# A change to a kernel

A Trainium2 kernel in Tile. Each change is traced through the code before it is run; then its result is given, and at the end why.

## The inputs

The reference program's inputs, by name, type and shape:

~~~text
x: float32 [16, 128, 1024]
ctx_4096: float32 [16, 128, 1024]
mask_SxS2_bk0: bool [128, 128]
L0_xattn_w_q: float32 [1024, 1024]
L0_xattn_w_k: float32 [256, 1024]
L0_xattn_w_v: float32 [256, 1024]
L0_xattn_w_out: float32 [1024, 1024]
L0_ffn_w12: float32 [2048, 1024]
L0_ffn_b12: float32 [2048]
L0_ffn_w3: float32 [1024, 1024]
L0_ffn_b3: float32 [1024]
~~~

## The kernel

This version passes the check below.

~~~python
from collections import deque
from contextlib import ExitStack
import concourse.bass as bass
import concourse.tile as tile
from concourse import mybir
from concourse.bass import ds, ts
from concourse.masks import make_identity
from concourse._compat import with_exitstack
F32 = mybir.dt.float32
U8 = mybir.dt.uint8
AF = mybir.ActivationFunctionType
ALU = mybir.AluOpType
AX = mybir.AxisListType
PSUM = bass.MemoryType.PSUM
P = 128
D = 1024
KC = D // P
HC = KC // 2
B = 16
S = 128
G = 8
GH = 2
GL = 4
HPG = 4
DH = 32
KV = G * DH
BLK = 4
NBLK = B // BLK
TOK = BLK * S
QSCALE = 1.0 / DH**0.5
FMIN = -3.4028234663852886e38
EPS = 1e-5
M = 1024
NSLOT = 22
NTMP = 13
class Stream:
    def __init__(self):
        self.work, self.debt = deque(), 0.0
    def add(self, *gens):
        self.work.extend(gens)
    def run(self, cost):
        self.debt += cost
        while self.work and self.debt > 0:
            try:
                self.debt -= next(self.work[0])
            except StopIteration:
                self.work.popleft()
        if not self.work:
            self.debt = 0.0
    def finish(self):
        while self.work:
            self.run(1e9)
@with_exitstack
def xattn_ffn_kernel(
    ctx: ExitStack,
    tc: tile.TileContext,
    x: bass.AP,
    xT: bass.AP,
    ctxT: bass.AP,
    mask: bass.AP,
    wkv: bass.AP,
    wq: bass.AP,
    wo: bass.AP,
    w12: bass.AP,
    b12: bass.AP,
    w3: bass.AP,
    b3: bass.AP,
    out: bass.AP,
):
    nc = tc.nc
    ctx.enter_context(tc.manual_schedule(engines={mybir.EngineType.PE}))
    const = ctx.enter_context(tc.tile_pool(name="const", bufs=1))
    slots = ctx.enter_context(tc.tile_pool(name="slots", bufs=NSLOT))
    temps = ctx.enter_context(tc.tile_pool(name="temps", bufs=NTMP))
    small = ctx.enter_context(tc.tile_pool(name="small", bufs=8))
    ps_s = ctx.enter_context(tc.tile_pool(name="ps_s", bufs=4, space=PSUM))
    ps_g = ctx.enter_context(tc.tile_pool(name="ps_g", bufs=4, space=PSUM))
    def slot(shape, name):
        return slots.tile([P, *shape], F32, tag="slot", name=name)
    def temp(shape, name):
        return temps.tile([P, *shape], F32, tag="tmp", name=name)
    def bank(name, pool=ps_g):
        return pool.tile([P, 512], F32, tag="ps", name=name)
    ident = const.tile([P, P], F32, tag="ident", name="ident")
    make_identity(nc, ident)
    fmin = const.tile([P, 1], F32, tag="fmin", name="fmin")
    nc.gpsimd.memset(fmin, FMIN)
    eps = const.tile([P, 1], F32, tag="eps", name="eps")
    nc.gpsimd.memset(eps, EPS)
    drop = const.tile([P, S], U8, tag="drop", name="drop")
    b12_sb = const.tile([P, 2 * KC], F32, tag="b12", name="b12_sb")
    def load(src, shape, name):
        t = slot(shape, name)
        nc.sync.dma_start(t, src)
        return t
    def chain(ps, pairs, cost=0.87, start=True, stop=True):
        for i, (lhsT, rhs) in enumerate(pairs):
            nc.tensor.matmul(
                ps, lhsT, rhs, start=start and i == 0, stop=stop and i == len(pairs) - 1,
                skip_group_check=True,
            )
            yield cost
    def mean_var(xt, dst, name):
        st = small.tile([P, 2, nc.vector.BN_STATS_DIM], F32, tag="st", name=f"st_{name}")
        for h in range(2):
            nc.vector.bn_stats(st[:, h, :], xt[:, ts(h, 512)])
        mv = small.tile([P, 2], F32, tag="mv", name=f"mv_{name}")
        nc.vector.bn_aggr(mv, st)
        nc.vector.tensor_copy(dst, mv)
    def inv_std(mr):
        nc.scalar.activation(mr[:, 1, :], mr[:, 1, :], AF.Sqrt, bias=eps)
        nc.vector.reciprocal(mr[:, 1, :], mr[:, 1, :])
    def weight_sums(Bs, name, eng):
        (B11, B12), (B21, B22) = Bs
        T1, T2, T4 = (slot([HC, 512], f"{name}_T{i}") for i in (1, 2, 4))
        eng.tensor_sub(T1, B12, B11)
        eng.tensor_sub(T2, B22, T1)
        eng.tensor_sub(B12, B22, B12)
        eng.tensor_sub(T4, B21, T2)
        return {1: B11, 2: B21, 3: B22, 4: T4, 5: T1, 6: T2, 7: B12}
    def left_sums(As, name, eng):
        (A11, A12), (A21, A22) = As
        Sm = slot([4, HC, P], f"{name}_S")
        S1, S2, S3, S4 = (Sm[:, i] for i in range(4))
        eng.tensor_add(S1, A21, A22)
        eng.tensor_sub(S2, S1, A11)
        eng.tensor_sub(S3, A11, A21)
        eng.tensor_sub(S4, A12, S2)
        return {1: A11, 2: A12, 3: S4, 4: A22, 5: S1, 6: S2, 7: S3}
    def product(A, R, i):
        return [(A[i][:, c, :], R[i][:, c, :]) for c in range(HC)]
    def seven(A, R, name, pool, done):
        b1 = bank(f"{name}_b1", pool)
        yield from chain(b1, product(A, R, 1), stop=False)
        p1 = temp([512], f"{name}_p1")
        nc.scalar.copy(p1, b1)
        b6 = bank(f"{name}_b6", pool)
        yield from chain(b6, product(A, R, 6))
        u1 = temp([512], f"{name}_u1")
        nc.vector.tensor_add(u1, b6, p1)
        b5 = bank(f"{name}_b5", pool)
        yield from chain(b5, product(A, R, 5), stop=False)
        u3 = temp([512], f"{name}_u3")
        nc.vector.tensor_add(u3, b5, u1)
        yield from chain(b1, product(A, R, 2), start=False)
        done((0, 0), None, b1)
        b7 = bank(f"{name}_b7", pool)
        yield from chain(b7, product(A, R, 7), stop=False)
        done((1, 1), u3, b7)
        yield from chain(b5, product(A, R, 3), start=False)
        done((0, 1), u1, b5)
        yield from chain(b7, product(A, R, 4), start=False)
        done((1, 0), u1, b7)
    blocks = [{} for _ in range(NBLK)]
    def load_ctx(b):
        blocks[b]["ctx"] = [load(ctxT[b, h], [HC, TOK], f"ctx_{b}_{h}") for h in range(2)]
    def load_x(b):
        blk = blocks[b]
        blk["xs"] = [load(x[ds(4 * b + 2 * i, 2)].rearrange("t p d -> p t d"), [2, D], f"xs_{b}_{i}") for i in range(2)]
        blk["xT"] = [load(xT[b, h], [HC, TOK], f"xT_{b}_{h}") for h in range(2)]
        blk["mr"] = small.tile([P, 2, BLK], F32, tag="mra", name=f"mr_a{b}")
    def stats(b, t):
        blk = blocks[b]
        mean_var(blk["xs"][t // 2][:, t % 2, :], blk["mr"][:, :, t], f"a{b}_{t}")
    def spread(b):
        blk = blocks[b]
        mr = blk["mr"]
        inv_std(mr)
        there = tc.dram_tile([2, BLK, P], F32, name=f"mr_dram_{b}")
        nc.sync.dma_start(there.rearrange("k t p -> p k t"), mr)
        blk["mrb"] = []
        for k in range(2):
            t = temp([TOK], f"mrb_{b}_{k}")
            nc.sync.dma_start(t, there[k].rearrange("t p -> (t p)").partition_broadcast(P))
            blk["mrb"].append(t)
    def spread_by_PE(b):
        blk = blocks[b]
        mr = blk["mr"]
        inv_std(mr)
        n = 2 * BLK
        pt = bank(f"mrt_{b}")
        nc.tensor.transpose(pt[:n, :P], mr.rearrange("p k t -> p (k t)"), ident)
        rows = temp([P], f"rows_{b}")[:n]
        nc.vector.tensor_copy(rows, pt[:n, :P])
        pick = slot([n, P], "pick")[:n]
        nc.vector.tensor_copy(pick, ident[:n, :n].unsqueeze(2).to_broadcast([n, n, P]))
        blk["mrb"] = []
        for k in range(2):
            ps = bank(f"mrp_{b}_{k}")
            for t in range(BLK):
                nc.tensor.matmul(ps[:, ts(t, P)], pick[:, k * BLK + t, :], rows, start=True, stop=True)
            tt = temp([TOK], f"mrb_{b}_{k}")
            nc.scalar.copy(tt, ps)
            blk["mrb"].append(tt)
    def norm(b, k):
        blk = blocks[b]
        t = blk["xT"][k // HC][:, k % HC, :]
        nc.vector.tensor_sub(t, t, blk["mrb"][0])
        nc.vector.tensor_mul(t, t, blk["mrb"][1])
    def key_value(b):
        blk = blocks[b]
        kv = slot([2, 2, TOK], f"kv_{b}")
        blk["KT"], blk["V"] = kv[:, 0], kv[:, 1].rearrange("p a (t v) -> p (a t) v", t=2)
    def key_pair(b, c, k):
        return wkv_sb[k // HC][:, k % HC, ts(c, P)], blocks[b]["ctx"][k // HC][:, k % HC, :]
    def value_pair(b, t, k):
        return blocks[b]["ctx"][k // HC][:, k % HC, ts(t, S)], wkv_sb[k // HC][:, k % HC, KV:]
    def put_keys(b, c, ps):
        nc.scalar.activation(blocks[b]["KT"][:, c, :], ps, AF.Copy, scale=QSCALE)
    def put_values(b, t, ps):
        nc.vector.tensor_copy(blocks[b]["V"][:, t, :], ps[:, :KV])
    def keys(b):
        key_value(b)
        for c in range(GH):
            ps = bank(f"pk_{b}_{c}")
            yield from chain(ps, [key_pair(b, c, k) for k in range(KC)])
            put_keys(b, c, ps)
            norm(b, c)
        for t in range(BLK):
            ps = bank(f"pv_{b}_{t}")
            yield from chain(ps[:, :KV], [value_pair(b, t, k) for k in range(KC)], cost=0.48)
            put_values(b, t, ps)
            norm(b, 2 + t)
        norm(b, 6)
        norm(b, 7)
    def first_keys():
        key_value(0)
        pk = [bank(f"pk_0_{c}") for c in range(GH)]
        pv = [bank(f"pv_0_{t}", ps_s) for t in range(BLK)]
        for k in range(KC):
            ends = {"start": k == 0, "stop": k == KC - 1}
            for c in range(GH):
                nc.tensor.matmul(pk[c], *key_pair(0, c, k), **ends)
            for t in range(BLK):
                nc.tensor.matmul(pv[t][:, :KV], *value_pair(0, t, k), **ends)
        for c in range(GH):
            put_keys(0, c, pk[c])
        for t in range(BLK):
            put_values(0, t, pv[t])
    def query_pair(b, c, k):
        return wq_sb[c // HC][k // HC][:, k % HC, ts(c % HC, P)], blocks[b]["xT"][k // HC][:, k % HC, :]
    def put_queries(b, c, ps):
        nc.scalar.copy(blocks[b]["QT"][c // HPG][:, c % HPG, :], ps)
    def queries(b):
        blk = blocks[b]
        blk["QT"] = []
        for c in range(KC):
            if c % HPG == 0:
                blk["QT"].append(slot([HPG, TOK], f"QT_{b}_{c // HPG}"))
            if b + 1 < NBLK:
                if c == 1:
                    load_x(b + 1)
                if 2 <= c < 6:
                    stats(b + 1, c - 2)
                if c == 6:
                    spread(b + 1)
            if b == 0 and c < HPG:
                if c == 0:
                    pq = [bank(f"pq_0_{i}", ps_s) for i in range(HPG)]
                    for k in range(KC):
                        norm(0, k)
                        for i in range(HPG):
                            nc.tensor.matmul(pq[i], *query_pair(0, i, k), start=k == 0, stop=k == KC - 1)
                            yield 0.87
                put_queries(b, c, pq[c])
                continue
            ps = bank(f"pq_{b}_{c}")
            yield from chain(ps, [query_pair(b, c, k) for k in range(KC)])
            put_queries(b, c, ps)
    OT, spilled = {}, {}
    def scores(b, bt, gh):
        blk = blocks[b]
        toks = ts(bt % BLK, S)
        ps = [bank(f"s_{bt}_{gh}_{gl}", ps_s).rearrange("p (h k) -> p h k", h=HPG) for gl in range(GL)]
        for j in range(HPG):
            for gl in range(GL):
                rows = ds(gl * DH, DH)
                nc.tensor.matmul(
                    ps[gl][:, j, :], blk["QT"][gh][rows, j, toks], blk["KT"][rows, gh, toks],
                    start=True, stop=True,
                )
        numbers = []
        for gl in range(GL):
            nc.vector.copy_predicated(
                ps[gl],
                drop.unsqueeze(1).to_broadcast([P, HPG, S]),
                fmin.unsqueeze(1).to_broadcast([P, HPG, S]),
            )
            nmax = small.tile([P, HPG], F32, tag="nmax", name=f"nmax_{bt}_{gh}_{gl}")
            nc.vector.tensor_reduce(nmax, ps[gl], AX.X, ALU.max, negate=True)
            p = temp([HPG, S], f"p_{bt}_{gh}_{gl}")
            total = small.tile([P, HPG], F32, tag="sum", name=f"sum_{bt}_{gh}_{gl}")
            for j in range(HPG):
                nc.scalar.activation(
                    p[:, j, :], ps[gl][:, j, :], AF.Exp, bias=nmax[:, j : j + 1],
                    accum_out=total[:, j : j + 1],
                )
            inv = small.tile([P, HPG], F32, tag="inv", name=f"inv_{bt}_{gh}_{gl}")
            nc.vector.reciprocal(inv, total)
            nc.gpsimd.tensor_mul(p, p, inv.unsqueeze(2).to_broadcast([P, HPG, S]))
            numbers.append(p)
        return numbers
    def flip(bt, gh, gl, p):
        pt = bank(f"pt_{bt}_{gh}_{gl}").rearrange("p (h k) -> p h k", h=HPG)
        for j in range(HPG):
            nc.tensor.transpose(pt[:, j, :], p[:, j, :], ident)
        pT = temp([HPG, S], f"pT_{bt}_{gh}_{gl}")
        nc.vector.tensor_copy(pT, pt)
        return pT
    def values(b, bt, gh, pTs):
        if bt % 2 == 0 and gh == 0:
            OT[bt // 2] = slot([2, KC, S], f"OT_{bt // 2}")
        o = bank(f"o_{bt}_{gh}").rearrange("p (h k) -> p h k", h=HPG)
        for gl in range(GL):
            nc.tensor.matmul(
                o[ds(gl * DH, DH), :, :], blocks[b]["V"][:, bt % BLK, ts(gh * GL + gl, DH)], pTs[gl],
                start=True, stop=True,
            )
        nc.scalar.copy(OT[bt // 2][:, bt % 2, ts(gh, HPG), :], o)
        if bt % 2 == 1 and gh == GH - 1 and b < 2:
            r = bt // 2
            spilled[r] = tc.dram_tile([P, 2, KC, S], F32, name=f"OT_dram_{r}")
            nc.sync.dma_start(spilled[r], OT.pop(r))
    x1_dram, xn_dram, xnT = {}, {}, {}
    def load_wo():
        wo_sb.extend([load(wo[h, j], [HC, 512], f"wo_{h}_{j}") for j in range(2)] for h in range(2))
        yield 0.0
    def load_pair(r):
        if r in spilled:
            OT[r] = load(spilled[r], [2, KC, S], f"OTr_{r}")
        xp = load(x[ds(2 * r, 2)].rearrange("t p d -> p t d"), [2, D], f"xp_{r}")
        pair_in[r] = xp
    pair_in, left_in = {}, {}
    def left_O(r):
        A = OT.pop(r)
        left_in[r] = left_sums([[A[:, t, ts(h, HC), :] for h in range(2)] for t in range(2)], f"O{r}", nc.gpsimd)
    def into(xp):
        def done(rc, s, ps):
            part = xp[:, rc[0], ts(rc[1], 512)]
            if s is not None:
                nc.gpsimd.tensor_add(part, part, s)
            nc.vector.tensor_add(part, part, ps)
        return done
    def O_round(r, pool, last):
        R = wo_R[0]
        xp = pair_in.pop(r)
        if r + 1 < B // 2:
            load_pair(r + 1)
        yield from seven(left_in.pop(r), R, f"O{r}", pool, into(xp))
        if r + 1 < B // 2:
            left_O(r + 1)
        after[r] = xp
    after = {}
    def settle(r):
        xp = after.pop(r)
        mr = small.tile([P, 2, 2], F32, tag="mrf", name=f"mr_f{r}")
        for t in range(2):
            mean_var(xp[:, t, :], mr[:, :, t], f"f{r}_{t}")
        inv_std(mr)
        xn = slot([2, D], f"xn_{r}")
        for t in range(2):
            nc.vector.tensor_scalar(
                xn[:, t, :], xp[:, t, :], mr[:, 0, t : t + 1], mr[:, 1, t : t + 1], ALU.subtract, ALU.mult,
            )
        x1_dram[r] = tc.dram_tile([P, 2, D], F32, name=f"x1_dram_{r}")
        nc.sync.dma_start(x1_dram[r], xp)
        if r < B // 4:
            xn_in[r] = xn
        else:
            xn_dram[r] = tc.dram_tile([P, 2, D], F32, name=f"xn_dram_{r}")
            nc.sync.dma_start(xn_dram[r], xn)
    xn_in = {}
    def turn(r, pool):
        b, half = divmod(r // 2, 2)
        if r not in xn_in:
            xn_in[r] = load(xn_dram[r], [2, D], f"xnr_{r}")
        if r % 4 == 0:
            xnT[b] = [[None, None], [None, None]]
        if r % 2 == 0:
            for h in range(2):
                xnT[b][h][half] = slot([HC, 512], f"xnT_{b}_{h}_{half}")
        xn = xn_in.pop(r)
        for t in range(2):
            for h in range(2):
                pt = bank(f"xt_{r}_{t}_{h}", pool).rearrange("p (c k) -> p c k", c=HC)
                for c in range(HC):
                    nc.tensor.transpose(pt[:, c, :], xn[:, t, ts(h * HC + c, P)], ident)
                    yield 0.17
                dst = xnT[b][h][half][:, :, ts(2 * (r % 2) + t, P)]
                if h == 0:
                    nc.vector.tensor_copy(dst, pt)
                else:
                    nc.scalar.copy(dst, pt)
    nc.sync.dma_start(drop, mask)
    wkv_sb = [slot([HC, 512], f"wkv_{h}") for h in range(2)]
    blocks[0]["ctx"] = [slot([HC, TOK], f"ctx_0_{h}") for h in range(2)]
    for h in range(2):
        for k in range(HC):
            nc.sync.dma_start(wkv_sb[h][:, k, :], wkv[h][:, k, :])
            nc.sync.dma_start(blocks[0]["ctx"][h][:, k, :], ctxT[0, h][:, k, :])
    load_x(0)
    wq_sb = [[load(wq[i, h], [HC, 512], f"wq_{i}_{h}") for h in range(2)] for i in range(2)]
    nc.sync.dma_start(b12_sb, b12)
    nc.vector.tensor_scalar(drop, drop, 0.0, None, ALU.is_equal)
    wo_sb, wo_R = [], []
    pools = (ps_g, ps_s)
    def sums_wo():
        wo_R.append(weight_sums(wo_sb, "wo", nc.vector))
        load_pair(0)
        left_O(0)
        yield 0.0
    stream = Stream()
    first_keys()
    for t in range(BLK):
        stats(0, t)
    spread_by_PE(0)
    load_ctx(1)
    stream.add(queries(0))
    stream.finish()
    pending = None
    EARLY = 3
    for b in range(NBLK):
        if b + 1 < NBLK:
            stream.add(keys(b + 1))
            if b + 2 == NBLK:
                stream.add(load_wo())
            stream.add(queries(b + 1))
            share = 86.0 / 8
        else:
            stream.add(sums_wo())
            stream.add(*(O_round(r, ps_g, False) for r in range(EARLY)))
            share = 24.4 * EARLY / 8
        for i in range(BLK * GH):
            bt, gh = b * BLK + i // GH, i % GH
            if b + 2 < NBLK and i == 4:
                load_ctx(b + 2)
            p = scores(b, bt, gh)
            stream.run(share * 0.4)
            pTs = []
            for gl in range(GL):
                if pending is not None:
                    pb, pbt, pgh, pp = pending
                    pTs.append(flip(pbt, pgh, gl, pp[gl]))
                stream.run(share * 0.15)
            if pending is not None:
                values(pb, pbt, pgh, pTs)
            pending = (b, bt, gh, p)
        if b + 1 < NBLK:
            stream.finish()
    pb, pbt, pgh, pp = pending
    stream.run(share * 0.5)
    pTs = [flip(pbt, pgh, gl, pp[gl]) for gl in range(GL)]
    stream.finish()
    values(pb, pbt, pgh, pTs)
    w12_in, w12_A = {}, {}
    def load_w12(T, m):
        w12_in[T, m] = load(w12[m], [4, HC, P], f"w12_{T}_{m}")
    def sums_w12(T, m):
        t = w12_in.pop((T, m))
        w12_A[T, m] = left_sums([[t[:, 2 * a + h] for h in range(2)] for a in range(2)], f"w12_{T}_{m}", nc.gpsimd)
    for r in range(EARLY):
        settle(r)
    for r in range(EARLY, B // 2):
        if r == 6:
            load_w12(0, 0)
            load_w12(0, 1)
        stream.add(O_round(r, pools[r % 2], True))
        if r < 7:
            stream.run(12.0)
            stream.work.appendleft(turn(r - EARLY, pools[(r + 1) % 2]))
        else:
            R = weight_sums(xnT.pop(0), "xnT0", nc.vector)
            sums_w12(0, 0)
        stream.finish()
        settle(r)
    hT = {}
    def gated(T, m):
        bg, bv = b12_sb[:, m : m + 1], b12_sb[:, KC + m : KC + m + 1]
        gate = {}
        def sigmoid(c, ps, src):
            sg = temp([512], f"sg_{T}_{m}_{c}")
            nc.scalar.activation(sg, src, AF.Sigmoid, bias=bg)
            nc.vector.scalar_tensor_tensor(sg, src, bg, sg, ALU.add, ALU.mult)
            gate[c] = sg
        def done(rc, s, ps):
            r, c = rc
            src = ps
            if s is not None:
                src = temp([512], f"c_{T}_{m}_{r}_{c}")
                nc.vector.tensor_add(src, ps, s)
            if r == 0:
                sigmoid(c, ps, src)
            else:
                held[c] = src
            if c in gate and c in held:
                nc.vector.scalar_tensor_tensor(
                    hT[T][m // HC][c][:, m % HC, :], held[c], bv, gate[c], ALU.add, ALU.mult,
                )
        held = {}
        return done
    def FFN1(T, R):
        hT[T] = [[None, None], [None, None]]
        for m in range(KC):
            if m % HC == 0:
                for c in range(2):
                    hT[T][m // HC][c] = slot([HC, 512], f"hT_{T}_{m // HC}_{c}")
            if m + 2 < KC:
                load_w12(T, m + 2)
            if m + 1 < KC:
                sums_w12(T, m + 1)
            yield from seven(w12_A.pop((T, m)), R, f"F{T}_{m}", pools[m % 2], gated(T, m))
    def left_h(T, u):
        h = hT[T]
        left_in[T, u] = left_sums([[h[k][c][:, :, ts(u, P)] for k in range(2)] for c in range(2)], f"h{T}_{u}", nc.gpsimd)
    b3_sb = slot([D], "b3_sb")
    nc.sync.dma_start(b3_sb, b3.partition_broadcast(P))
    def load_x1(T, u):
        xp = slot([2, D], f"x1_{T}_{u}")
        for c in range(2):
            t = 8 * T + 4 * c + u
            nc.sync.dma_start(xp[:, c, :], x1_dram[t // 2][:, t % 2, :])
        nc.gpsimd.tensor_add(xp, xp, b3_sb.unsqueeze(1).to_broadcast([P, 2, D]))
        pair_in[T, u] = xp
    def FFN2(T, u, pool):
        xp = pair_in.pop((T, u))
        if u + 1 < 4:
            load_x1(T, u + 1)
            left_h(T, u + 1)
        put = into(xp)
        def done(rc, s, ps):
            put(rc, s, ps)
            r, c = rc
            nc.sync.dma_start(out[8 * T + 4 * r + u][:, ts(c, 512)], xp[:, r, ts(c, 512)])
        yield from seven(left_in.pop((T, u)), w3_R, f"y{T}_{u}", pool, done)
    for T in range(2):
        stream.add(FFN1(T, R))
        if T == 0:
            stream.run(24.0)
            w3_sb = [[load(w3[h, j], [HC, 512], f"w3_{h}_{j}") for j in range(2)] for h in range(2)]
            stream.run(24.0)
            w3_R = weight_sums(w3_sb, "w3", nc.vector)
        stream.finish()
        load_x1(T, 0)
        left_h(T, 0)
        for u in range(4):
            stream.add(FFN2(T, u, pools[u % 2]))
            if T == 0:
                if u < 2:
                    stream.run(6.0)
                    for r in (4 + 2 * u, 5 + 2 * u):
                        stream.work.appendleft(turn(r, pools[(u + 1) % 2]))
                        stream.run(12.0)
                if u == 3:
                    R = weight_sums(xnT.pop(1), "xnT1", nc.vector)
                    load_w12(1, 0)
                    load_w12(1, 1)
                    sums_w12(1, 0)
            stream.finish()
def _blocks(wT):
    import numpy as np
    k, n = wT.shape
    return np.ascontiguousarray(wT.reshape(2, HC, P, n // 512, 512).transpose(0, 3, 2, 1, 4))
def kernel(**inputs):
    import numpy as np
    import concourse.bacc as bacc
    from concourse.bass_utils import run_bass_kernel_spmd
    a = {k: np.asarray(v) for k, v in inputs.items()}
    wq, wo = a["L0_xattn_w_q"], a["L0_xattn_w_out"]
    wq = wq.reshape(GH, GL, HPG, DH, D).transpose(0, 2, 1, 3, 4).reshape(D, D)
    wo = wo.reshape(D, GH, GL, HPG, DH).transpose(0, 1, 3, 2, 4).reshape(D, D)
    wkv = np.concatenate([a["L0_xattn_w_k"], a["L0_xattn_w_v"]], axis=0)
    w12 = a["L0_ffn_w12"].reshape(2, KC, P, 2, HC, P).transpose(1, 5, 0, 3, 4, 2)
    xT, ctxT = (
        a[n].reshape(NBLK, TOK, 2, HC, P).transpose(0, 2, 4, 3, 1) for n in ("x", "ctx_4096")
    )
    ins = {
        "x": a["x"],
        "xT": xT,
        "ctxT": ctxT,
        "mask": a["mask_SxS2_bk0"],
        "wkv": _blocks(wkv.T)[:, 0],
        "wq": _blocks(wq.T).transpose(1, 0, 2, 3, 4),
        "wo": _blocks(wo.T),
        "w12": w12.reshape(KC, P, 4, HC, P),
        "b12": a["L0_ffn_b12"].reshape(2 * KC, P).T,
        "w3": _blocks(a["L0_ffn_w3"].T),
        "b3": a["L0_ffn_b3"],
    }
    nc = bacc.Bacc("TRN2", target_bir_lowering=False, num_devices=1)
    arrays, args = {}, []
    for name, v in ins.items():
        v = np.ascontiguousarray(v)
        arrays[f"in_{name}_dram"] = v
        args.append(
            nc.dram_tensor(f"in_{name}_dram", v.shape, mybir.dt.from_np(v.dtype), kind="ExternalInput").ap()
        )
    args.append(nc.dram_tensor("out_0_dram", (B, S, D), F32, kind="ExternalOutput").ap())
    with tile.TileContext(nc) as tc:
        xattn_ffn_kernel(tc, *args)
    r = run_bass_kernel_spmd(nc, [arrays], core_ids=[0])
    return r.results[0]["out_0_dram"]
~~~

## The check

Each version is built for the chip and then run in the instruction-level simulator with its race detector on. The run must end, and the outputs must be finite and agree with the reference within bounds. A version can fail by a data race, a semaphore race, a deadlock, NaN or inf, wrong values, a read of memory that it has not written, or a refusal by the build. The simulator fills memory that was never written with NaN and refuses most reads of bytes that still belong to an earlier tile. Tile gives a tile its slot at its first write; tiles of one tag take their slots in the order in which the code first writes them, while other ready work may be reordered; a deadlock over slots is found when the kernel is built.

## Change 1, to the kernel above

~~~diff
--- before.py
+++ after.py
@@ -173,7 +173,12 @@
             t = temp([TOK], f"mrb_{b}_{k}")
             nc.sync.dma_start(t, there[k].rearrange("t p -> (t p)").partition_broadcast(P))
             blk["mrb"].append(t)
-    def spread_by_PE(b):
+    def make_pick():
+        n = 2 * BLK
+        pick = slot([n, P], "pick")[:n]
+        nc.vector.tensor_copy(pick, ident[:n, :n].unsqueeze(2).to_broadcast([n, n, P]))
+        return pick
+    def spread_by_PE(b, pick):
         blk = blocks[b]
         mr = blk["mr"]
         inv_std(mr)
@@ -182,8 +187,6 @@
         nc.tensor.transpose(pt[:n, :P], mr.rearrange("p k t -> p (k t)"), ident)
         rows = temp([P], f"rows_{b}")[:n]
         nc.vector.tensor_copy(rows, pt[:n, :P])
-        pick = slot([n, P], "pick")[:n]
-        nc.vector.tensor_copy(pick, ident[:n, :n].unsqueeze(2).to_broadcast([n, n, P]))
         blk["mrb"] = []
         for k in range(2):
             ps = bank(f"mrp_{b}_{k}")
@@ -317,7 +320,7 @@
                 start=True, stop=True,
             )
         nc.scalar.copy(OT[bt // 2][:, bt % 2, ts(gh, HPG), :], o)
-        if bt % 2 == 1 and gh == GH - 1 and b < 2:
+        if bt % 2 == 1 and gh == GH - 1 and b + 1 < NBLK:
             r = bt // 2
             spilled[r] = tc.dram_tile([P, 2, KC, S], F32, name=f"OT_dram_{r}")
             nc.sync.dma_start(spilled[r], OT.pop(r))
@@ -362,6 +365,7 @@
             nc.vector.tensor_scalar(
                 xn[:, t, :], xp[:, t, :], mr[:, 0, t : t + 1], mr[:, 1, t : t + 1], ALU.subtract, ALU.mult,
             )
+        nc.gpsimd.tensor_add(xp, xp, b3_sb.unsqueeze(1).to_broadcast([P, 2, D]))
         x1_dram[r] = tc.dram_tile([P, 2, D], F32, name=f"x1_dram_{r}")
         nc.sync.dma_start(x1_dram[r], xp)
         if r < B // 4:
@@ -391,16 +395,16 @@
                     nc.vector.tensor_copy(dst, pt)
                 else:
                     nc.scalar.copy(dst, pt)
-    nc.sync.dma_start(drop, mask)
     wkv_sb = [slot([HC, 512], f"wkv_{h}") for h in range(2)]
     blocks[0]["ctx"] = [slot([HC, TOK], f"ctx_0_{h}") for h in range(2)]
     for h in range(2):
         for k in range(HC):
             nc.sync.dma_start(wkv_sb[h][:, k, :], wkv[h][:, k, :])
-            nc.sync.dma_start(blocks[0]["ctx"][h][:, k, :], ctxT[0, h][:, k, :])
+            nc.scalar.dma_start(blocks[0]["ctx"][h][:, k, :], ctxT[0, h][:, k, :])
     load_x(0)
     wq_sb = [[load(wq[i, h], [HC, 512], f"wq_{i}_{h}") for h in range(2)] for i in range(2)]
     nc.sync.dma_start(b12_sb, b12)
+    nc.sync.dma_start(drop, mask)
     nc.vector.tensor_scalar(drop, drop, 0.0, None, ALU.is_equal)
     wo_sb, wo_R = [], []
     pools = (ps_g, ps_s)
@@ -410,15 +414,16 @@
         left_O(0)
         yield 0.0
     stream = Stream()
+    pick = make_pick()
     first_keys()
     for t in range(BLK):
         stats(0, t)
-    spread_by_PE(0)
+    spread_by_PE(0, pick)
     load_ctx(1)
     stream.add(queries(0))
     stream.finish()
     pending = None
-    EARLY = 3
+    EARLY = 4
     for b in range(NBLK):
         if b + 1 < NBLK:
             stream.add(keys(b + 1))
@@ -429,7 +434,7 @@
         else:
             stream.add(sums_wo())
             stream.add(*(O_round(r, ps_g, False) for r in range(EARLY)))
-            share = 24.4 * EARLY / 8
+            share = (24.4 * EARLY - 20.0) / 8
         for i in range(BLK * GH):
             bt, gh = b * BLK + i // GH, i % GH
             if b + 2 < NBLK and i == 4:
@@ -448,8 +453,11 @@
         if b + 1 < NBLK:
             stream.finish()
     pb, pbt, pgh, pp = pending
-    stream.run(share * 0.5)
-    pTs = [flip(pbt, pgh, gl, pp[gl]) for gl in range(GL)]
+    stream.run(9.0)
+    pTs = []
+    for gl in range(GL):
+        pTs.append(flip(pbt, pgh, gl, pp[gl]))
+        stream.run(2.5)
     stream.finish()
     values(pb, pbt, pgh, pTs)
     w12_in, w12_A = {}, {}
@@ -458,6 +466,8 @@
     def sums_w12(T, m):
         t = w12_in.pop((T, m))
         w12_A[T, m] = left_sums([[t[:, 2 * a + h] for h in range(2)] for a in range(2)], f"w12_{T}_{m}", nc.gpsimd)
+    b3_sb = slot([D], "b3_sb")
+    nc.sync.dma_start(b3_sb, b3.partition_broadcast(P))
     for r in range(EARLY):
         settle(r)
     for r in range(EARLY, B // 2):
@@ -466,8 +476,9 @@
             load_w12(0, 1)
         stream.add(O_round(r, pools[r % 2], True))
         if r < 7:
-            stream.run(12.0)
-            stream.work.appendleft(turn(r - EARLY, pools[(r + 1) % 2]))
+            for i in ((0,), (1, 2), (3,))[r - EARLY]:
+                stream.run(8.0)
+                stream.work.appendleft(turn(i, pools[(r + 1) % 2]))
         else:
             R = weight_sums(xnT.pop(0), "xnT0", nc.vector)
             sums_w12(0, 0)
@@ -512,14 +523,11 @@
     def left_h(T, u):
         h = hT[T]
         left_in[T, u] = left_sums([[h[k][c][:, :, ts(u, P)] for k in range(2)] for c in range(2)], f"h{T}_{u}", nc.gpsimd)
-    b3_sb = slot([D], "b3_sb")
-    nc.sync.dma_start(b3_sb, b3.partition_broadcast(P))
     def load_x1(T, u):
         xp = slot([2, D], f"x1_{T}_{u}")
         for c in range(2):
             t = 8 * T + 4 * c + u
             nc.sync.dma_start(xp[:, c, :], x1_dram[t // 2][:, t % 2, :])
-        nc.gpsimd.tensor_add(xp, xp, b3_sb.unsqueeze(1).to_broadcast([P, 2, D]))
         pair_in[T, u] = xp
     def FFN2(T, u, pool):
         xp = pair_in.pop((T, u))
~~~

### Trace

1. Hunks in order.
- `make_pick` takes the two pick lines out of `spread_by_PE`; same "slot" tag and shape.
- The spill condition goes from `b < 2` to `b + 1 < NBLK`: OT_4 and OT_5 now go to DRAM.
- `settle` adds `b3_sb` to `xp` before the `x1_dram` store.
- The `drop` load moves after `b12_sb`; the first ctx loads move to `nc.scalar`.
- `pick` is made before `first_keys()`.
- `EARLY` is 4; `share` in the last block is 9.7.
- The last flips interleave with the stream.
- `b3_sb` is loaded before the first `settle`.
- The turns are spread as `((0,), (1, 2), (3,))[r - EARLY]`.
- The late `b3_sb` load and the add in `load_x1` go.

2. Is `pick` written before PE reads it, and does it fit? `nc.vector.tensor_copy(pick, ident[:n, :n]...)` stands before `first_keys()`, and `make_identity` before that. `spread_by_PE` keeps its own `n = 2 * BLK` and takes `pick` as a parameter. First writes of "slot": wkv 2, ctx_0 2, xs_0 2, xT_0 2, wq 4 = 12, pick 13, kv_0 14, ctx_1 16, QT_0_0 17, load_x(1) 21. By QT_0_1, pick, xs_0 and ctx_0 are finished with, through earlier instructions. Nothing here needs a later release.

3. Is `drop` converted before its data lands? `nc.sync.dma_start(drop, mask)` directly precedes `nc.vector.tensor_scalar(drop, drop, ...)`, and both are tracked accesses of one tile. `scores` reads it much later. The ACT-queue loads are plain copies into SBUF; the Trainium skill's DMA page assigns plain copies to SP or ACT, and each chunk's matmul depends on its own tile.

4. Does every spilled OT come back before its use? Pair r is spilled in `values` when `pb` is 0, 1 or 2: r = 0 to 5. Pair 5 ends at bt=11, gh=1, which is pending and runs in block 3 at i=0, with `pb` = 2, so it is spilled there. Loads: `sums_wo` loads pair 0; `O_round(r)` calls `load_pair(r + 1)`. Pair 4 is loaded in `O_round(3)` and pair 5 in `O_round(4)`, after block 3, so `spilled[5]` exists. Pairs 6 and 7 stay in `OT`; `left_O(6)` runs in `O_round(5)`, after the last `values`. The indices close.

5. Can `EARLY = 4` run out of the 22 slots? Start of block 3: kv_2, kv_3, QT_3 2, wo 4, OT_5, then T1, T2, T4, OTr_0, xp_0, S = 15. In the middle of `O_round(3)`: wo with sums 7, xp_0 to xp_3 4, OTr_3 and S_3, OTr_4 and xp_4, kv_3 and QT_3 3, OT_6 and OT_7 2 = 20. `left_O(4)` adds S_4, 21 at most, and the round's matmuls free OTr_3 and S_3. It fits even without counting that release.

6. Does the settling fit? After `values` kv_3 and the QTs are gone: 7 + OTr_4, xp_4, S_4 + OT_6, OT_7 + b3_sb = 13, with xp_0 to xp_3 17, with xn_0 to xn_3 21. xp_0 to xp_3 leave once their `x1_dram` stores are done, which wait on nothing later.

7. Rounds 4 to 7, by hand.
- r=4: 17 after those stores, + OTr_5 and xp_5 = 19, turn(0) adds two xnT = 21 and then frees xn_0. With S_5 in and OTr_4, S_4 out, 19; xn_4 makes 20; its stores leave 18.
- r=5: xp_6 19; turn(1) frees xn_1, turn(2) adds two xnT = 20 and frees xn_2; S_6 replaces OTr_5 and S_5: 18. Settling adds xn_5, 19, and leaves 17.
- r=6: two w12 and xp_7 make 20, turn(3) frees xn_3, S_7 enters, OT_6 and S_6 leave, settling leaves 17.
- r=7: wo 7, OT_7, xp_7, S_7, b3, xnT 4, w12 2 = 17; xnT sums make 20, S of w12 21.

If xp and xn stores of the preceding settle are still in flight, a first write waits for those stores, and they need only vector, scalar, gpsimd and DMA work already issued. No cycle is found.

8. Do the turns cover xnT? The tuple gives 0; 1 and 2; 3 for r = 4, 5, 6. `turn(0)` and `turn(2)` make half 0 and half 1 of both h; `turn(1)` and `turn(3)` fill the other columns. `xn_in` holds r < `B // 4` = 4, so all four are in SBUF. `weight_sums(xnT.pop(0), ...)` at r=7 finds four complete tiles, because `stream.finish()` ended round 6.

9. Could the interleaved turns or flips lock PSUM? A turn uses `pools[(r + 1) % 2]`, the round `pools[r % 2]`, so they do not compete. The last flips and `seven` share `ps_g`, four banks. `seven` holds b1 and b5, or b5 and b7, across yields, with b6 short-lived; b1 is drained by `done((0, 0), None, b1)` issued before b7's matmuls. A flip's `pt` is emptied by its own vector copy. PE therefore waits only for copies already issued.

10. Does the tail exhaust the 13 temps? Inside the block: 4 pending p, 4 new p, one extra pT while a p drains, and p1, u1, u3 = 12. In the tail only 4 p remain; 4 pT held until `values`, one p draining and 3 of `seven` are well below 13. `stream.finish()` before `values` does not need the pT slots.

11. Is the bias added exactly once, and not into the normalised values? `tensor_scalar(xn...)` and `mean_var` read `xp` before the gpsimd add in code order, and the tile's dependencies order the write after those reads. The store follows the add. All eight pairs pass through `settle`; `load_x1` no longer adds. The broadcast `tensor_add` has SBUF operands only, legal on GpSimd, which may not touch PSUM. `b3_sb` is assigned and loaded before the first `settle(r)`, and its last reader is `settle(7)`, so the FFN has one slot more.

12. Are there leftover references to removed lines? `FFN2` and `load_x1` do not name `b3_sb`; `share` feeds only `stream.run` in the loop, since the tail uses 9.0 and 2.5. Those numbers only shift where the stream's work is interleaved, which also moves the first writes of its tiles.

13. Weighing: the riskiest new access is the reload of OT_5 after the wider spill, closed by `spilled[r]` being set in block 3's i=0 `values` while `load_pair(5)` comes only in `O_round(4)`. The tightest count above, up to round 7, is 21 of 22 slots, with further waits on earlier stores. The forecast is a pass, with a slot deadlock as the remaining risk.

Verdict before the run: it passes the check (chance of passing: 88 in 100).

### Result

The version passed the check. It also gave the right result on a Trainium2 chip.

## Why change 1 passed

A near version read memory that it had not written, or went out of bounds:

~~~text
RuntimeError: Attempt to read data for sbuf tensor xnT_0_0_1_4786 (id: 837) accessed memory that's potentially conflicting with
  - O5_S_4630 (line 79, id: 813)
~~~

From that version to this one:

~~~diff
--- before.py
+++ after.py
@@ -477,6 +477,7 @@
         stream.add(O_round(r, pools[r % 2], True))
         if r < 7:
-            stream.run(12.0)
-            stream.work.appendleft(turn(r - EARLY, pools[(r + 1) % 2]))
+            for i in ((0,), (1, 2), (3,))[r - EARLY]:
+                stream.run(8.0)
+                stream.work.appendleft(turn(i, pools[(r + 1) % 2]))
         else:
             R = weight_sums(xnT.pop(0), "xnT0", nc.vector)
~~~

With `EARLY = 4` the loop `for r in range(EARLY, B // 2)` has only three trips with `r < 7`: 4, 5 and 6. Four turns are needed: `turn(0)` and `turn(1)` fill half 0 of `xnT[0]`, `turn(2)` and `turn(3)` half 1. The line `for i in ((0,), (1, 2), (3,))[r - EARLY]:` runs 0; 1 and 2; 3, and `stream.finish()` completes them before `weight_sums(xnT.pop(0), "xnT0", nc.vector)` at r=7.

The near version's `turn(r - EARLY, ...)` gives only 0, 1, 2. `turn(2)` makes `xnT_0_0_1` and, through `ts(2 * (r % 2) + t, P)`, fills columns 0 to 255 of each chunk; `turn(3)` would have filled 256 to 511. `weight_sums` reads the whole tile as B12, so the unwritten half still holds an earlier tile, which the message names as `O5_S_4630`. The reading instruction is likely `eng.tensor_sub(T1, B12, B11)`; the message names only the tiles. In the kernel before the change `EARLY = 3` gave r = 3 to 6, four trips, so `turn(r - EARLY)` covered 0 to 3. The rule that most reads must not touch bytes that still belong to an earlier tile comes from the check's own text and the message; the missing turn comes from the code.

The trace in hindsight. Step 8 decided it: it enumerates 0; 1 and 2; 3 and ties `stream.finish()` to the read at r=7. The slot counts recount to 15, 20 and 21 in step 5, 13, 17 and 21 in step 6, and a peak of 21 of 22 in step 7. The pass settles the remaining doubt of a slot deadlock, for this build. Step 13 ranked the reload of OT_5 as the riskiest access, while the near version broke at the turns that step 8 had closed.

To carry over. When a change raises a start constant such as `EARLY` that also shortens a loop, list by hand which indices the loop's per-trip work still reaches, and check that every part of each tile read afterwards has been written.
